# A change to a kernel

A Trainium2 kernel in raw Bass. Each change is traced through the code before it is run; then its result is given, and at the end why.

## The inputs

From the reference program:

~~~python
kernel_name = 'mk_vit_tower_d1_tok_img256_2c0ea5'
~~~

The reference program's inputs, by name, type and shape:

~~~text
x: float32 [4, 64, 512, 64]
L0_tok_W: float32 [256, 1152]
L0_attn_W_qkv: float32 [256, 768]
L0_attn_b_qkv: float32 [768]
L0_attn_W_out: float32 [256, 256]
L0_attn_b_out: float32 [256]
L0_ffn_router_w: float32 [8, 256]
L0_ffn_w1: float32 [8, 256, 256]
L0_ffn_b1: float32 [8, 256]
L0_ffn_w2: float32 [8, 256, 256]
L0_ffn_b2: float32 [8, 256]
~~~

## The kernel

This version passes the check below. Parts that the changes do not touch are left out, as marked.

~~~python
from contextlib import ExitStack
import concourse.bass as bass
from concourse import mybir
F32 = mybir.dt.float32
F32R = mybir.dt.float32r
F16 = mybir.dt.float16
U32 = mybir.dt.uint32
ALU = mybir.AluOpType
ACT = mybir.ActivationFunctionType
AX = mybir.AxisListType
ds = bass.ds
P = 128
B, C, T, V = 4, 64, 512, 64
D = 256
E = 8
# ... lines 16 to 18 left out
TILES = NT // P
CHUNK_TILES = 4
CHUNKS = TILES // CHUNK_TILES
CT = CHUNK_TILES * P
KC = C * PATCH // P
# ... lines 24 to 26 left out
DC = D // P
FREQ = [(0, f) for f in range(PATCH // 2 + 1)] + [(1, f) for f in range(1, PATCH // 2)]
KW = len(FREQ) * C // P
WS = 64.0
KS = 256.0
EPS_LN, EPS_DIV, EPS_NORM = 1e-5, 1e-7, 1e-12
BLOCK = 256
# ... lines 34 to 39 left out
def build(nc, a, out):
    ctx = ExitStack()
    with ctx:
        def sb(name, shape, dt):
            return ctx.enter_context(nc.sbuf_tensor(name, shape, dt))
        def sem(name):
            return ctx.enter_context(nc.semaphore(name))
# ... lines 47 to 51 left out
        w_q = sb("w_q", [P, 2, DC, D], F16)
        w_vo = sb("w_vo", [P, 2, DC, D], F16)
        w_vo32 = sb("w_vo32", [P, DC, D], F32)
        w_r = sb("w_r", [P, 2, DC, E], F16)
        w_1 = sb("w_1", [P, 2, E, DC, D], F16)
        w_2 = sb("w_2", [P, 2, E, DC, D], F16)
        bvo = sb("bvo", [P, D], F32)
        row_k = sb("row_k", [P, D], F16)
        row_o = sb("row_o", [P, D], F16)
# ... lines 61 to 67 stand in the diff
        zeros = sb("zeros", [P, D + 2], F16)
        ident = sb("ident", [P, P], F32)
        ident16 = sb("ident16", [P, P], F16)
        earlier = sb("earlier", [P, P], F16)
        ones16 = sb("ones16", [P, P], F16)
# ... lines 73 to 98 left out
        q2 = view(0, 1024).rearrange("p (c t) -> p c t", c=DC)
        q4 = view(1024, 1024).rearrange("p (c t) -> p c t", c=DC)
        q4s = view(2048, 512)
        xn2_32 = view(2560, 1024).rearrange("p (t d) -> p t d", t=4)
        xn2 = view(3584, 2048, F16).rearrange("p (t d) -> p t d", t=8)
# ... lines 104 to 107 left out
        q2_hi = x_hi[:, 1, 0:1024].rearrange("p (c t) -> p c t", c=DC)
        q2_lo = x_lo[:, 1, 0:1024].rearrange("p (c t) -> p c t", c=DC)
        q4_hi = x_hi[:, 1, 1024:1536]
        q4_lo = x_lo[:, 1, 1024:1536]
        xg = [view(512 * n, 512, F16).rearrange("p (h d) -> p h d", h=2) for n in range(UC)]
        xT = [view(1536 + 512 * n, 512, F16).rearrange("p (c t) -> p c t", c=4) for n in range(UC)]
        g32 = [view(3072 + 512 * n, 512) for n in range(UC)]
        g_hi = [view(4608 + 512 * n, 256, F16) for n in range(UC)]
        g_lo = [view(4864 + 512 * n, 256, F16) for n in range(UC)]
        yg = [[view(512 * n + 256 * s, 256) for s in range(2)] for n in range(4)]
        mixed = [view(2048 + 256 * n, 256) for n in range(4)]
        summed = [view(3072 + 256 * n, 256) for n in range(4)]
        st = sb("st", [P, 4, 6], F32)
# ... lines 121 to 140 stand in the diff
        slot_u = sb("slot_u", [P, 4, 2], U32)
        slots = sb("slots", [P, TILES, 2], F32)
        e_all = sb("e_all", [P, TILES, 2], F32)
        rows_at = sb("rows_at", [P, TILES, 2], U32)
        e_shift = sb("e_shift", [P, E], F32)
# ... lines 146 to 164 left out
        bank = [ctx.enter_context(nc.psum_tensor(f"bank{n}", [P, 512], F32)) for n in range(8)]
        def half(n, s):
            return bank[n][:, D * s:D * s + D]
        phase_end, waited = sem("phase_end"), sem("waited")
        coef_made, w_made, w_kept = sem("coef_made"), sem("w_made"), sem("w_kept")
        loaded = sem("loaded")
        loaded2 = sem("loaded2")
        x_in = [sem(f"x_in{q}") for q in range(4)]
        x_hi_done, x_lo_done = sem("x_hi_done"), sem("x_lo_done")
        h_made, h_kept = sem("h_made"), sem("h_kept")
        var_made, sd_made = sem("var_made"), sem("sd_made")
        xn_made, xn_hi_made, xn_lo_made = sem("xn_made"), sem("xn_hi_made"), sem("xn_lo_made")
        xn_turned, xnT_hi_made, xnT_lo_made = sem("xn_turned"), sem("xnT_hi_made"), sem("xnT_lo_made")
        k_made, k2_made, k_scaled = sem("k_made"), sem("k2_made"), sem("k_scaled")
# ... lines 179 to 191 stand in the diff
            sem("xn2_turned"), sem("xn2T_made"), sem("logits_made"), sem("logits_read"))
# ... lines 193 to 198 stand in the diff
        xg_in = [sem(f"xg_in{n}") for n in range(UC)]
        xg_turned, xT_made = sem("xg_turned"), sem("xT_made")
        up_made, gelu_made, g_hi_made, g_split = sem("up_made"), sem("gelu_made"), sem("g_hi_made"), sem("g_split")
        down_made, y_made = sem("down_made"), sem("y_made")
        y_stored = [sem(f"y_stored{n}") for n in range(UC)]
        slot_copied = sem("slot_copied")
        y_in = [sem(f"y_in{n}") for n in range(4)]
        out_made = sem("out_made")
        out_stored = [sem(f"out_stored{n}") for n in range(4)]
# ... lines 208 to 212 left out
        def settled(eng):
            eng.sem_inc(waited, 1)
        def three(eng, o, hi, lo, w_hi, w_lo, first, last, free=False):
            eng.matmul(o, hi, w_hi, start=first, stop=False, skip_group_check=free)
            eng.matmul(o, lo, w_hi, start=False, stop=False, skip_group_check=free)
            return eng.matmul(o, hi, w_lo, start=False, stop=last, skip_group_check=free)
# ... lines 219 to 226 left out
        def run_c(eng, step, last):
            for n in range(2 * UC):
                step(n, n)
            with eng.Fori(2, NBLOCKS // UC) as it:
                for n in range(UC):
                    step(it * UC + n, 2 * UC + n)
            for n in range(NBLOCKS, last):
# ... lines 234 to 241 stand in the diff
        LAST_B = TILES + 8
        block = ctx.enter_context(nc.Block())
        @block.sync
        def _(sp):
            def load(o, i):
# ... lines 247 to 274 left out
            with sp.Fori(0, B) as b:
                with sp.Fori(0, CHUNKS) as c:
                    for q in range(4):
                        sp.wait_ge(x_hi_done, 4 * (b * CHUNKS + c) + q + 1)
                        sp.wait_ge(x_lo_done, 4 * (b * CHUNKS + c) + q + 1)
# ... lines 280 to 282 left out
                def store_rows(i, n):
                    sp.wait_ge(xn2_hi_made, b * TILES + i + 1)
                    sp.wait_ge(xn2_lo_made, b * TILES + i + 1)
                    sp.dma_start(xn2_rows[ds(i * P, P), :], xn2[:, n % 8, :])\
                      .then_inc(xn2_stored[n % 8], 16)
# ... lines 288 to 309 left out
        def _(pe):
# ... lines 311 to 317 left out
            for k in range(KC):
                for q in range(KW):
                    mm = pe.matmul(half(k // 2, k % 2), f_c[:, q, k, :], f_w[:, q, :], start=q == 0, stop=q == KW - 1)
                if k % 2:
                    mm.then_inc(w_made, 1)
            for d in range(DC):
                for c in range(DC):
                    mm = pe.matmul(half(4, d), w_vT_f[:, c, d * P:d * P + P], w_out_f[:, c, :], start=c == 0, stop=c == 1)
            mm.then_inc(w_made, 1)
            for c in range(DC):
                mm = pe.matmul(half(5, 0), bv_b[:, c, :], w_out_f[:, c, :], start=c == 0, stop=c == 1)
# ... lines 329 to 331 left out
            with pe.Fori(0, B) as b:
# ... lines 333 to 335 left out
                def step_a(i, n):
                    g = b * TILES + i
                    if n < TILES:
# ... lines 339 to 345 left out
                        for k in range(KC):
                            at = k % 4 * XQ + (2 * s + k // 4) * V
                            hi, lo = x_hi[:, par, at:at + P], x_lo[:, par, at:at + P]
                            mm = three(pe, o, hi, lo, w_tok[:, 0, k, :], w_tok[:, 1, k, :], k == 0, k == KC - 1)
                        mm.then_inc(h_made, 1)
                    if 4 <= n < TILES + 4:
# ... lines 352 to 355 left out
                        for d in range(DC):
                            mm = pe.transpose(half((2, 7)[n % 2], 0)[:, d * P:d * P + P], xn32[:, n % 4, d * P:d * P + P],
                                              ident[:, :])
                        mm.then_inc(xn_turned, 1)
                    if 5 <= n < TILES + 5:
# ... lines 361 to 366 left out
                        for d in range(DC):
                            hi, lo = [xnT[:, x, d, ds((i - 5) * P, P)] for x in range(2)]
                            three(pe, o, hi, lo, w_k[:, 0, d, :], w_k[:, 1, d, :], d == 0, False)
                        pe.matmul(o, first2[:, :], row_k[:, :], start=False, stop=True).then_inc(k_made, 1)
                    if n >= 6:
# ... lines 372 to 374 left out
                        for c in range(DC):
                            hi, lo = [k[:, s, c * P:c * P + P] for k in (k2_hi, k2_lo)]
                            mm = three(pe, bank[4 + c][:, 0:D + 1], hi, lo, xn_hi[:, r, 0:D + 1], xn_lo[:, r, 0:D + 1],
                                       False, n == TILES + 5, free=True)
                        mm.then_inc(kx_added, 1)
                run(pe, step_a, LAST_A)
                all_meet(pe, 3 + 4 * b)
                def queries(first, before):
                    pe.wait_ge(q2_made, before)
                    for f in range(DC):
                        for d in range(DC):
                            hi, lo = [xnT[:, x, d, ds(first * P, CT)] for x in range(2)]
                            w_hi, w_lo = [w_q[:, x, d, f * P:f * P + P] for x in range(2)]
                            mm = three(pe, bank[6 + f][:, :], w_hi, w_lo, hi, lo, d == 0, d == 1)
                    mm.then_inc(q_made, 1)
                queries(0, b * CHUNKS)
                pe.wait_ge(kx_kept, b + 1)
                for c in range(DC):
                    for d in range(DC):
                        mm = pe.transpose(bank[0][:, d * D + c * P:d * D + c * P + P], kxs[:, c, d * P:d * P + P],
                                          ident[:, :])
                mm.then_inc(kx_turned, 1)
                for c in range(DC):
                    mm = pe.matmul(bank[2][:, 2 * c:2 * c + 2], k4acc[:, c * P:c * P + P], ones32[:, :], start=True, stop=True)
                mm.then_inc(norms_made, 1)
                pe.wait_ge(kxT_kept, b + 1)
                for c in range(DC):
                    for d in range(DC):
                        mm = pe.matmul(half(1, c), kxT[:, d * D + c * P:d * D + c * P + P], w_vo32[:, d, :],
                                       start=d == 0, stop=d == 1)
                mm.then_inc(m_summed, 1)
                pe.wait_ge(m_ready, b + 1)
                def step_b(i, n):
# ... lines 408 to 429 stand in the diff
                        for d in range(DC):
                            hi, lo = [xnT[:, x, d, ds(i * P, P)] for x in range(2)]
                            three(pe, o, hi, lo, w_vo[:, 0, d, :], w_vo[:, 1, d, :], d == 0, False)
# ... lines 433 to 442 stand in the diff
                        mm.then_inc(xn2_turned, 1)
# ... lines 444 to 451 stand in the diff
                            mm = three(pe, o, hi, lo, w_r[:, 0, d, :], w_r[:, 1, d, :], d == 0, d == 1)
                        mm.then_inc(logits_made, 1)
                    if n >= TILES and n % 4 == 3:
                        pe.wait_ge(p2_used, (b + 1) * TILES)
# ... lines 456 to 470 stand in the diff
                    mm = pe.transpose(bank[7][:, hh * P:hh * P + P], ids_rows32[:, hh * P:hh * P + P], ident[:, :])
                mm.then_inc(ids_turned, 1)
                pe.wait_ge(blocks_made, b + 1)
                def turn(i, n):
                    if n >= UC or not isinstance(i, int):
# ... lines 476 to 481 left out
                    for hh in range(2):
                        for x in range(4):
                            mm = pe.transpose(o[:, x * BLOCK + hh * P:x * BLOCK + hh * P + P],
                                              xg[n % UC][:, hh, x * P:x * P + P], ident16[:, :])
                    mm.then_inc(xg_turned, 1)
                def expert(i):
                    return pe.value_load(blk_e[0:1, ds(i, 1)], min_val=0, max_val=E - 1)
                def up(i, n, e):
# ... lines 490 to 493 left out
                    for f in range(DC):
                        for d in range(DC):
                            w_hi, w_lo = [w_1[:, x, ds(e, 1), d, f * P:f * P + P].rearrange("p o n -> p (o n)")
                                          for x in range(2)]
                            mm = three(pe, half(1 + s, f), w_hi, w_lo, xT[s][:, d, :], xT[s][:, 2 + d, :],
                                       d == 0, d == 1)
                    mm.then_inc(up_made, 1)
                def down(i, n, e):
# ... lines 502 to 505 left out
                    for hh in range(2):
                        o = half(4 + s, hh)
                        for f in range(DC):
                            hi, lo = [x[s][:, f * BLOCK + hh * P:f * BLOCK + hh * P + P] for x in (g_hi, g_lo)]
                            w_hi, w_lo = [w_2[:, x, ds(e, 1), f, :].rearrange("p o n -> p (o n)") for x in range(2)]
                            three(pe, o, hi, lo, w_hi, w_lo, f == 0, False)
                        mm = pe.matmul(o, first2[:, :], row_2[:, ds(e, 1), :].rearrange("p o n -> p (o n)"),
                                       start=False, stop=True)
                    mm.then_inc(down_made, 1)
# ... lines 515 to 527 left out
        def _(act):
            act.wait_ge(loaded, 16 * SETUP_LOADS)
            for k in range(KC):
                act.wait_ge(w_made, k // 2 + 1)
                ins = act.activation(w_tok[:, 0, k, :], half(k // 2, k % 2), ACT.Copy)
# ... lines 533 to 543 left out
            for q in range(4):
                act.wait_ge(x_in[q], 16)
                act.activation(x_hi[:, 0, q * XQ:(q + 1) * XQ], x_raw[:, q, :], ACT.Copy).then_inc(x_hi_done, 1)
            all_meet(act, 2)
            with act.Fori(0, B) as b:
                def step_a(i, n):
# ... lines 550 to 556 left out
                    if 4 <= n < TILES + 4:
                        t = g - 4
                        act.wait_ge(xn_turned, t + 1)
                        act.activation(xnT[:, 0, :, ds((i - 4) * P, P)],
                                       half((2, 7)[n % 2], 0).rearrange("p (c t) -> p c t", c=DC), ACT.Copy).then_inc(xnT_hi_made, 1)
# ... lines 562 to 565 left out
                    if 5 <= n < TILES + 5:
# ... lines 567 to 575 left out
                        act.activation(k2_hi[:, s, :], k2[:, s, :], ACT.Copy, scale=k_scale[:, s:s + 1]).then_inc(k2_hi_made, 1)
                        if n >= 7:
                            act.wait_ge(k4_added, t - 1)
                        act.activation(k4[:, s, :], k2[:, s, :], ACT.Square, scale=k_scale[:, s:s + 1]).then_inc(k4_made, 1)
                    if n % 4 == 3 and n < TILES:
                        act.wait_ge(var_made, chunk_of(b, i, n) + 1)
                        act.activation(sd[:, :], mv[:, :, 1], ACT.Sqrt, bias=eps_ln[:, 0:1]).then_inc(sd_made, 1)
                        for s in range(4):
                            act.wait_ge(xn_made, g - 3 + s + 1)
                            if n >= 8:
                                act.wait_ge(kx_added, g - 3 + s - 7)
# ... lines 587 to 637 stand in the diff
                act.wait_ge(blocks_made, b + 1)
                settled(act)
                def step_c(i, n):
                    if n < NBLOCKS:
                        s = n % UC
                        e = act.value_load(blk_e[0:1, ds(i, 1)], min_val=0, max_val=E - 1)
# ... lines 644 to 646 left out
                        for f in range(DC):
                            ins = act.activation(g32[s][:, f * BLOCK:f * BLOCK + BLOCK], half(1 + s, f), ACT.Gelu,
                                                 scale=1.0 / WS,
                                                 bias=col_1[:, ds(e, 1), f:f + 1].rearrange("p o n -> p (o n)"))
                        ins.then_inc(gelu_made, 1)
                    if n >= 1:
                        s = (n - 1) % UC
                        act.wait_ge(down_made, b * NBLOCKS + i - 1 + 1)
                        act.activation(g32[s][:, :], bank[4 + s][:, :], ACT.Copy, scale=1.0 / WS).then_inc(y_made, 1)
# ... lines 656 to 659 left out
        def _(dve):
            f_c = xnT[:].rearrange("p a c t -> p (a c t)").bitcast(F32)
            coef = x_raw[:, 0, 128:256]
            pair = x_raw[:, 0, 256:320]
            dve.memset(ones_r[:, :].bitcast(F32), 1.0)
            dve.memset(ones32[:, :], 1.0)
# ... lines 666 to 674 stand in the diff
            for c in range(DC):
                dve.tensor_copy(x_raw[:, 2, c * P:c * P + P], bv_col[:, 2 + c:3 + c].to_broadcast([P, P]))
            dve.tensor_tensor(f_c.rearrange("p (n c) -> p n c", c=C),
                              coef.unsqueeze(2).to_broadcast([P, P, C]),
                              pair.unsqueeze(1).to_broadcast([P, P, C]), ALU.mult).then_inc(coef_made, 1)
            dve.tensor_copy(ident16[:, :], ident[:, :])
            dve.tensor_copy(earlier[:, :], x_raw[:, 0, 0:P])
            dve.tensor_scalar(first2[:, :], ones16[:, :], pick[:, 0:1], None, ALU.mult)
            dve.drain()
            dve.scalar_tensor_tensor(out=first2[:, :], in0=ones16[:, :], scalar=pick[:, 1:2], in1=first2[:, :],
                                     op0=ALU.mult, op1=ALU.add)
            w_qkv = scr[:, 2048:3584].rearrange("p (c n) -> p c n", c=DC)
# ... lines 687 to 693 stand in the diff
                    dve.tensor_reduce(means[:, 2 * x + c:2 * x + c + 1], w_qkv[:, c, x * D:x * D + D], AX.X, ALU.add)
                dve.tensor_reduce(means[:, 4 + x:5 + x], b_qkv[:, x * D:x * D + D], AX.X, ALU.add)
            dve.drain()
            dve.tensor_scalar(means[:, 0:6], means[:, 0:6], 1.0 / D, None, ALU.mult)
            dve.drain()
# ... lines 699 to 753 left out
            def layernorm(stats_n, sem_var, sem_sd, wait_sd):
                dve.drain()
                for s in range(4):
                    ins = dve.bn_aggr(mv[:, s, :], st[:, s, :])
                ins.then_inc(sem_var, 1)
                dve.wait_ge(sem_sd, wait_sd)
                dve.reciprocal(rstd[:, :], sd[:, :])
                dve.drain()
            with dve.Fori(0, B) as b:
                def step_a(i, n):
                    g = b * TILES + i
                    if 4 <= n < TILES + 4:
                        t = g - 4
                        dve.wait_ge(xnT_hi_made, t + 1)
                        dve.tensor_tensor(xnT[:, 1, :, ds((i - 4) * P, P)],
                                          half((2, 7)[n % 2], 0).rearrange("p (c t) -> p c t", c=DC),
                                          xnT[:, 0, :, ds((i - 4) * P, P)], ALU.subtract).then_inc(xnT_lo_made, 1)
                    if n < TILES:
                        q, par = n % 4, n // 4 % 2
                        dve.wait_ge(x_hi_done, 4 * chunk_of(b, i, n) + 4 + q + 1)
# ... lines 774 to 778 left out
                    if 5 <= n < TILES + 5:
# ... lines 780 to 785 left out
                        dve.reciprocal(k_scale[:, s:s + 1], k_eps[:, :]).then_inc(k_scaled, 1)
                        dve.wait_ge(k2_hi_made, t + 1)
                        dve.scalar_tensor_tensor(out=k2_lo[:, s, :], in0=k2[:, s, :], scalar=k_scale[:, s:s + 1],
                                                 in1=k2_hi[:, s, :], op0=ALU.mult, op1=ALU.subtract).then_inc(k2_lo_made, 1)
                    if n % 4 == 3 and n < TILES:
                        layernorm(n, var_made, sd_made, chunk_of(b, i, n) + 1)
                        for s in range(4):
# ... lines 793 to 795 left out
                            dve.tensor_scalar(xn32[:, s, :], h[:, ds(i - 3 + s, 1), :].rearrange("p o d -> p (o d)"),
                                              mv[:, s, 0:1], rstd[:, s:s + 1], ALU.subtract, ALU.mult).then_inc(xn_made, 1)
                        for s in range(4):
                            dve.wait_ge(xn_hi_made, g - 3 + s + 1)
                            dve.tensor_tensor(xn_lo[:, (n - 3 + s) % 8, 0:D], xn32[:, s, :], xn_hi[:, (n - 3 + s) % 8, 0:D],
                                              ALU.subtract).then_inc(xn_lo_made, 1)
                dve.memset(xn_hi[:, :, D:D + 1], 1.0)
# ... lines 803 to 821 stand in the diff
                dve.reciprocal(minv[:, 0, :], minv[:, 1, :])
                dve.drain()
                dve.tensor_scalar(minv[:, 1, :], minv[:, 0, :], 1.0 / (KS * float(NT) ** 0.5), None, ALU.mult)
                dve.wait_ge(m_summed, b + 1)
                for c in range(DC):
                    dve.scalar_tensor_tensor(out=m32[:, c, :], in0=bvo[:, :], scalar=kxs[:, c, D:D + 1], in1=half(1, c),
                                             op0=ALU.mult, op1=ALU.add)
                dve.drain()
                for c in range(DC):
                    dve.tensor_scalar(m_at[:, 0, c, 0:D], m32[:, c, :], minv[:, 1, c:c + 1], None, ALU.mult)
                dve.drain()
                for c in range(DC):
# ... lines 834 to 904 stand in the diff
                        dve.tensor_reduce(slot_f[:, :, :], hot_pos[:, :, :, :], AX.X, ALU.add)
                        dve.drain()
                        dve.wait_ge(ids_stored, 128 * G)
                        dve.tensor_copy(slots[:, ds(i - 11, 4), :], slot_f[:, :, :])
# ... lines 909 to 931 stand in the diff
                dve.drain()
                dve.tensor_tensor(cmp_t[:, :, :], cnt[:, :].unsqueeze(2).to_broadcast([P, E, REGION]),
                                  thr[:, :].unsqueeze(1).to_broadcast([P, E, REGION]), ALU.is_gt)
                dve.drain()
                dve.tensor_reduce(n_blk[:, :], cmp_t[:, :, :], AX.X, ALU.add)
                dve.drain()
                dve.tensor_tensor(cum_m[:, :, :], n_blk[:, :].unsqueeze(1).to_broadcast([P, E, E]), upto[:, :, :], ALU.mult)
# ... lines 939 to 1142 left out
    ins = {k: nc.dram_tensor(k + "_in", v.shape, F32, kind="ExternalInput").ap() for k, v in arrays.items()}
# ... lines 1144 to 1148 left out
~~~

## The check

Each version is built for the chip and then run in the instruction-level simulator with its race detector on. The run must end, and the outputs must be finite and agree with the reference within bounds. A version can fail by a data race, a semaphore race, a deadlock, NaN or inf, wrong values, a read of memory that it has not written, or a refusal by the build. The simulator fills memory that was never written with NaN and refuses most reads of bytes that still belong to an earlier tile.

## Change 1, to the kernel above

~~~diff
--- before.py
+++ after.py
@@ -61,7 +61,7 @@
         row_2 = sb("row_2", [P, E, D], F16)
         col_q = sb("col_q", [P, DC], F32)
         col_1 = sb("col_1", [P, E, DC], F32)
-        m_at = sb("m_at", [P, 2, DC, D + 2], F32R)
+        m_at = sb("m_at", [P, 2, DC, D], F32R)
         ones_r = sb("ones_r", [P, 2], F32R)
         ones32 = sb("ones32", [P, 2], F32)
         first2 = sb("first2", [P, P], F16)
@@ -121,20 +121,23 @@
         mv = sb("mv", [P, 4, 2], F32)
         sd = sb("sd", [P, 4], F32)
         rstd = sb("rstd", [P, 4], F32)
-        add_by = sb("add_by", [P, 2, 4], F32)
+        norm_by = sb("norm_by", [P, 2, 4], F32)
         k2s = sb("k2s", [P, 2], F32)
         k_eps = sb("k_eps", [P, 1], F32)
         k_scale = sb("k_scale", [P, 2], F32)
-        q_n = sb("q_n", [P, 2], F32)
-        r_tmp = sb("r_tmp", [P, 2, 5], F32)
+        q_n = sb("q_n", [P, 4], F32)
+        q_guard = sb("q_guard", [P, 4], F32)
+        r_q = sb("r_q", [P, 4], F32)
+        w_means = sb("w_means", [P, 6], F32)
         att = sb("att", [P, 2, D], F32)
         top = sb("top", [P, 4, 8], F32)
         top_i = sb("top_i", [P, 4, 8], U32)
-        e_f = sb("e_f", [P, 4, 2], F32)
         gap = sb("gap", [P, TILES], F32)
+        e_now = sb("e_now", [P, 4, 2], F32)
         hot = sb("hot", [P, 4, 2, E], F32)
         sel = sb("sel", [P, 4, E], F16)
-        before = sb("before", [P, 5, E], F16)
+        chunk_sel = sb("chunk_sel", [P, E], F32)
+        before = sb("before", [P, E], F16)
         pos = sb("pos", [P, 4, E], F32)
         hot_pos = sb("hot_pos", [P, 4, 2, E], F32)
         slot_f = sb("slot_f", [P, 4, 2], F32)
@@ -179,13 +182,14 @@
         k2_hi_made, k2_lo_made, k4_made = sem("k2_hi_made"), sem("k2_lo_made"), sem("k4_made")
         k4_added, kx_added = sem("k4_added"), sem("kx_added")
         q_made, q2_made, q4_made, q4_summed = sem("q_made"), sem("q2_made"), sem("q4_made"), sem("q4_summed")
-        q2_split, q4_hi_made, q4_split = sem("q2_split"), sem("q4_hi_made"), sem("q4_split")
+        q2_hi_made, q2_split, q4_hi_made, q4_split = sem("q2_hi_made"), sem("q2_split"), sem("q4_hi_made"), sem("q4_split")
+        s4_made = sem("s4_made")
         kx_kept, kx_turned, kxT_kept = sem("kx_kept"), sem("kx_turned"), sem("kxT_kept")
         norms_made, norms_rooted, m_summed, m_ready = (
             sem("norms_made"), sem("norms_rooted"), sem("m_summed"), sem("m_ready"))
         p2_made, p1_made, q_rooted = sem("p2_made"), sem("p1_made"), sem("q_rooted")
         p2_used, p1_used = sem("p2_used"), sem("p1_used")
-        var2_made, sd2_made = sem("var2_made"), sem("sd2_made")
+        var2_made, sd2_made, rstd2_made, h_added = sem("var2_made"), sem("sd2_made"), sem("rstd2_made"), sem("h_added")
         xn2_made, xn2_hi_made, xn2_lo_made = sem("xn2_made"), sem("xn2_hi_made"), sem("xn2_lo_made")
         xn2_stored = [sem(f"xn2_stored{n}") for n in range(8)]
         xn2_turned, xn2T_made, logits_made, logits_read = (
@@ -193,6 +197,7 @@
         sel_made, ranks_made, slots_made, ids_stored = (
             sem("sel_made"), sem("ranks_made"), sem("slots_made"), sem("ids_stored"))
         counts_made, exp_made, blocks_made = sem("counts_made"), sem("exp_made"), sem("blocks_made")
+        before_made = sem("before_made")
         block_rows_made, ids_in, ids_read, ids_turned, ids_kept = (
             sem("block_rows_made"), sem("ids_in"), sem("ids_read"), sem("ids_turned"), sem("ids_kept"))
         ids_copied = sem("ids_copied")
@@ -234,8 +239,6 @@
                 step(n, n)
         def chunk_of(b, i, n):
             return b * CHUNKS + i // 4
-        def stored_before(b, i, n):
-            return 16 * (b * (TILES // 8)) + 16 * (i // 8)
         def quarter_in(b, i, n):
             return 16 * (chunk_of(b, i, n) + 2)
         LAST_A = TILES + 6
@@ -408,22 +411,27 @@
                     g = b * TILES + i
                     if n < TILES:
                         s, u = n % 4, n % 2
-                        if s == 0 and n + 4 < TILES:
-                            queries(i + 4, step_chunk(b, i) + 1)
                         if s == 0:
+                            if n + 4 < TILES:
+                                queries(i + 4, step_chunk(b, i) + 1)
+                            pe.wait_ge(q4_split, step_chunk(b, i) + 1)
+                            if n >= 8:
+                                pe.wait_ge(xn2T_made, g - 5)
+                            for t in range(4):
+                                o = bank[4][:, D + 2 * t:D + 2 * t + 2]
+                                pe.matmul(o, q4_hi[:, t * P:t * P + P], ones_r[:, :], start=True, stop=False)
+                                mm = pe.matmul(o, q4_lo[:, t * P:t * P + P], ones_r[:, :], start=False, stop=True)
+                            mm.then_inc(s4_made, 1)
                             pe.wait_ge(q2_split, step_chunk(b, i) + 1)
-                            pe.wait_ge(q4_split, step_chunk(b, i) + 1)
                         if n >= 2:
                             pe.wait_ge(p2_used, g - 1)
-                        o = bank[1 + u][:, 0:D + 2]
+                        if n >= 11 and s == 3:
+                            ranks(b, i, u)
+                        o = half(1 + u, 0)
                         for c in range(DC):
                             hi, lo = [q[:, c, s * P:s * P + P] for q in (q2_hi, q2_lo)]
-                            three(pe, o, hi, lo, m_at[:, 0, c, :], m_at[:, 1, c, :], c == 0, c == 1)
-                        if n >= 11 and s == 3:
-                            ranks(b, i, u)
-                        o = bank[1 + u][:, 260:262]
-                        pe.matmul(o, q4_hi[:, s * P:s * P + P], ones_r[:, :], start=True, stop=False)
-                        pe.matmul(o, q4_lo[:, s * P:s * P + P], ones_r[:, :], start=False, stop=True).then_inc(p2_made, 1)
+                            mm = three(pe, o, hi, lo, m_at[:, 0, c, :], m_at[:, 1, c, :], c == 0, c == 1)
+                        mm.then_inc(p2_made, 1)
                         if n >= 2:
                             pe.wait_ge(p1_used, g - 1)
                         o = half(3 * u, 0)
@@ -433,10 +441,11 @@
                         pe.matmul(o, first2[:, :], row_o[:, :], start=False, stop=True).then_inc(p1_made, 1)
                     if 5 <= n < TILES + 5:
                         t, s = g - 5, (n - 5) % 2
-                        pe.wait_ge(xn2_hi_made, t + 1)
                         pe.wait_ge(xn2_lo_made, t + 1)
                         if n >= 6:
                             pe.wait_ge(xn2T_made, t)
+                        if n < TILES and n % 4 == 0:
+                            pe.wait_ge(q_rooted, step_chunk(b, i) + 1)
                         o = half(4, 0).bitcast(F16)
                         for x in range(4):
                             mm = pe.transpose(o[:, x * P:x * P + P], xn2[:, (n - 5) % 8, x * P:x * P + P], ident16[:, :])
@@ -444,8 +453,8 @@
                     if 6 <= n < TILES + 6:
                         t, s, r = g - 6, (n - 6) % 2, (n - 6) % 4
                         pe.wait_ge(xn2T_made, t + 1)
-                        if n >= 7:
-                            pe.wait_ge(logits_read, t)
+                        if n >= 10 and r == 0:
+                            pe.wait_ge(logits_read, b * CHUNKS + (i - 10) // 4 + 1)
                         o = bank[5][:, E * r:E * r + E]
                         for d in range(DC):
                             hi, lo = [xn2T[:, s, (2 * x + d) * P:(2 * x + d) * P + P] for x in range(2)]
@@ -456,15 +465,19 @@
                         ranks(b, i, n % 2)
                 def ranks(b, i, u):
                     pe.wait_ge(sel_made, b * CHUNKS + (i - 11) // 4 + 1)
-                    o = bank[1 + u][:, 264:264 + 4 * E]
-                    pe.matmul(o, earlier[:, :], sel[:].rearrange("p t e -> p (t e)"), start=True, stop=False)
-                    pe.matmul(o, ones16[:, :], before[:, 0:4, :].rearrange("p t e -> p (t e)"), start=False, stop=True)\
+                    pe.wait_ge(before_made, b * CHUNKS + (i - 11) // 4)
+                    o = bank[1 + u][:, D:D + 4 * E].rearrange("p (t e) -> p t e", e=E)
+                    pe.matmul(o, earlier[:, :], sel[:, :, :], start=True, stop=False)
+                    for t in range(3):
+                        pe.matmul(o[:, t + 1:4, :], ones16[:, :], sel[:, t, :].unsqueeze(1).to_broadcast([P, 3 - t, E]),
+                                  start=False, stop=False)
+                    pe.matmul(o, ones16[:, :], before[:, :].unsqueeze(1).to_broadcast([P, 4, E]), start=False, stop=True)\
                       .then_inc(ranks_made, 1)
                 def step_chunk(b, i):
                     return b * CHUNKS + i // 4
                 run(pe, step_b, LAST_B, TILES - 8)
-                pe.wait_ge(sel_made, (b + 1) * CHUNKS)
-                pe.matmul(bank[5][:, 0:E], ones16[:, :], before[:, 4, :], start=True, stop=True).then_inc(counts_made, 1)
+                pe.wait_ge(before_made, (b + 1) * CHUNKS)
+                pe.matmul(bank[5][:, 0:E], ones16[:, :], before[:, :], start=True, stop=True).then_inc(counts_made, 1)
                 all_meet(pe, 4 + 4 * b)
                 pe.wait_ge(ids_read, b + 1)
                 for hh in range(2):
@@ -587,51 +600,70 @@
                             act.activation(xn_hi[:, (n - 3 + s) % 8, 0:D], xn32[:, s, :], ACT.Copy).then_inc(xn_hi_made, 1)
                 run(act, step_a, LAST_A)
                 all_meet(act, 3 + 4 * b)
-                def squares(G, c):
+                def squares(G):
                     act.wait_ge(q_made, G + 1)
+                    act.wait_ge(q2_split, G)
                     for f in range(DC):
                         ins = act.activation(q2[:, f, :], bank[6 + f][:, :], ACT.Square, scale=1.0 / WS, bias=col_q[:, f:f + 1])
                     ins.then_inc(q2_made, 1)
-                    act.drain()
+                    act.wait_ge(q2_made, G + 1)
                     act.activation(q4[:].rearrange("p c t -> p (c t)"), q2[:].rearrange("p c t -> p (c t)"), ACT.Square)\
                        .then_inc(q4_made, 1)
-                def high_parts(G):
-                    act.wait_ge(p2_made, G * 4)
-                    act.activation(q2_hi, q2[:], ACT.Copy).then_inc(q4_hi_made, 1)
+                def q4_high(G):
+                    act.wait_ge(s4_made, G)
                     act.wait_ge(q4_summed, G + 1)
                     act.activation(q4_hi, q4s[:], ACT.Copy).then_inc(q4_hi_made, 1)
-                squares(b * CHUNKS, 0)
+                def q2_high(G):
+                    act.wait_ge(p2_made, G * 4)
+                    act.activation(q2_hi, q2[:], ACT.Copy).then_inc(q2_hi_made, 1)
+                squares(b * CHUNKS)
                 act.wait_ge(kx_turned, b + 1)
                 act.activation(kxT[:], bank[0][:, :], ACT.Copy).then_inc(kxT_kept, 1)
                 act.wait_ge(norms_made, b + 1)
                 act.activation(minv[:, 0, :], bank[2][:, 0:4:2], ACT.Sqrt).then_inc(norms_rooted, 1)
-                high_parts(b * CHUNKS)
+                q4_high(b * CHUNKS)
+                q2_high(b * CHUNKS)
                 def step_b(i, n):
                     g = b * TILES + i
-                    if n < TILES:
-                        u = n % 2
-                        act.wait_ge(p2_made, g + 1)
-                        if n >= 2:
-                            act.wait_ge(p2_used, g - 1)
-                        act.activation(q_n[:, u:u + 1], bank[1 + u][:, 260:261], ACT.Sqrt).then_inc(q_rooted, 1)
-                        if n % 4 == 3 and n + 4 < TILES + 0:
-                            squares(chunk_of(b, i, n) + 1, 0)
-                            high_parts(chunk_of(b, i, n) + 1)
+                    def normalise():
+                        t, s = g - 4, n % 4
+                        hi_ = h[:, ds(i - 4, 1), :].rearrange("p o d -> p (o d)")
+                        if n >= 8:
+                            act.wait_ge(xn2_lo_made, t - 3)
+                        settled(act)
+                        act.activation(xn2_32[:, s, :], hi_, ACT.Identity, scale=rstd[:, s:s + 1],
+                                       bias=norm_by[:, 1, s:s + 1]).then_inc(xn2_made, 1)
+                        if n >= 8:
+                            act.wait_ge(xn2_stored[(n - 4) % 8], 16 * (b * (TILES // 8)) + 16 * ((i - 4) // 8))
+                            settled(act)
+                        act.activation(hi_, hi_, ACT.Identity, scale=norm_by[:, 0, s:s + 1], bias=norm_by[:, 1, s:s + 1])\
+                           .then_inc(h_added, 1)
+                        act.wait_ge(xn2_made, t + 1)
+                        act.activation(xn2[:, (n - 4) % 8, 0:D], xn2_32[:, s, :], ACT.Copy).then_inc(xn2_hi_made, 1)
+                    if n < TILES and n % 4 == 0:
+                        act.wait_ge(s4_made, chunk_of(b, i, n) + 1)
+                        if n >= 4:
+                            act.wait_ge(p2_used, g - 3)
+                        act.activation(q_n[:, :], bank[4][:, D:D + 8:2], ACT.Sqrt).then_inc(q_rooted, 1)
+                    if 4 <= n < TILES + 4 and n % 4 != 0:
+                        normalise()
+                    if n % 4 == 1 and n + 4 < TILES + 1:
+                        squares(chunk_of(b, i, n) + 1)
+                    if n % 4 == 2 and n + 4 < TILES + 2:
+                        q4_high(chunk_of(b, i, n) + 1)
+                    if n % 4 == 3 and n + 4 < TILES + 3:
+                        q2_high(chunk_of(b, i, n) + 1)
                     if 5 <= n < TILES + 5:
                         t, s = g - 5, (n - 5) % 2
                         act.wait_ge(xn2_turned, t + 1)
                         if n >= 7:
                             act.wait_ge(logits_made, t - 1)
                         act.activation(xn2T[:, s, :], half(4, 0).bitcast(F16), ACT.Copy).then_inc(xn2T_made, 1)
-                    if n % 4 == 3 and n < TILES:
-                        act.wait_ge(var2_made, chunk_of(b, i, n) + 1)
+                    if n % 4 == 0 and 4 <= n < TILES + 4:
+                        act.wait_ge(var2_made, chunk_of(b, i, n))
                         act.activation(sd[:, :], mv[:, :, 1], ACT.Sqrt, bias=eps_ln[:, 0:1]).then_inc(sd2_made, 1)
-                        for s in range(4):
-                            act.wait_ge(xn2_made, g - 3 + s + 1)
-                            if n >= 8:
-                                act.wait_ge(xn2_stored[(n - 3 + s) % 8], stored_before(b, i, n))
-                                act.wait_ge(xn2_turned, g - 3 + s - 7)
-                            act.activation(xn2[:, (n - 3 + s) % 8, 0:D], xn2_32[:, s, :], ACT.Copy).then_inc(xn2_hi_made, 1)
+                        act.wait_ge(rstd2_made, chunk_of(b, i, n))
+                        normalise()
                 run(act, step_b, LAST_B, TILES - 8)
                 all_meet(act, 4 + 4 * b)
                 act.activation(gate[:, 0, :], gap[:, :], ACT.Exp, scale=-1.0 / WS).then_inc(exp_made, 1)
@@ -666,9 +698,6 @@
             dve.memset(ones16[:, :], 1.0)
             dve.memset(zeros[:, :], 0.0)
             dve.memset(eps_ln[:, :], EPS_LN)
-            dve.memset(m_at[:, 0, :, D:D + 1].bitcast(F32), 1.0)
-            dve.memset(m_at[:, 0, :, D + 1:D + 2].bitcast(F32), 0.0)
-            dve.memset(m_at[:, 1, :, D:D + 2].bitcast(F32), 0.0)
             dve.drain()
             dve.wait_ge(loaded, 16 * SETUP_LOADS)
             bv_col = scr[:, 5648:5652]
@@ -687,7 +716,7 @@
             w_r32 = scr[:, 4608:4624].rearrange("p (c n) -> p c n", c=DC)
             b_qkv = scr[:, 4624:5392]
             b_out = scr[:, 5392:5648]
-            means = r_tmp[:].rearrange("p a b -> p (a b)")
+            means = w_means
             tmp = x_raw[:, 1, 0:D]
             for x in range(2):
                 for c in range(DC):
@@ -803,19 +832,21 @@
                 dve.memset(xn_lo[:, :, D:D + 1], 0.0)
                 run(dve, step_a, LAST_A)
                 all_meet(dve, 3 + 4 * b)
-                def split_queries(G):
-                    dve.wait_ge(q4_hi_made, 2 * G + 1)
-                    dve.tensor_tensor(q2_lo, q2[:], q2_hi.bitcast(F32), ALU.subtract).then_inc(q2_split, 1)
+                def sum_q4(G):
                     dve.wait_ge(q4_made, G + 1)
                     dve.tensor_tensor(q4s[:], q4[:, 0, :], q4[:, 1, :], ALU.add).then_inc(q4_summed, 1)
-                    dve.wait_ge(q4_hi_made, 2 * G + 2)
+                def q4_low(G):
+                    dve.wait_ge(q4_hi_made, G + 1)
                     dve.tensor_tensor(q4_lo, q4s[:], q4_hi.bitcast(F32), ALU.subtract).then_inc(q4_split, 1)
+                def q2_low(G):
+                    dve.wait_ge(q2_hi_made, G + 1)
+                    dve.tensor_tensor(q2_lo, q2[:], q2_hi.bitcast(F32), ALU.subtract).then_inc(q2_split, 1)
                 for c in range(DC):
                     ins = dve.tensor_copy(kxs[:, c, :], bank[4 + c][:, 0:D + 1])
                 ins.then_inc(kx_kept, 1)
-                dve.memset(before[:, 4, :], 0.0)
+                dve.memset(before[:, :], 0.0)
                 dve.tensor_copy(ids_f[:, :], ids_0[:, :])
-                split_queries(b * CHUNKS)
+                sum_q4(b * CHUNKS)
                 dve.wait_ge(norms_rooted, b + 1)
                 dve.tensor_scalar(minv[:, 1, :], minv[:, 0, :], 1.0 / KS, EPS_NORM, ALU.mult, ALU.max)
                 dve.drain()
@@ -834,71 +865,72 @@
                     ins = dve.scalar_tensor_tensor(out=m_at[:, 1, c, 0:D], in0=m32[:, c, :], scalar=minv[:, 1, c:c + 1],
                                                    in1=m_at[:, 0, c, 0:D].bitcast(F32), op0=ALU.mult, op1=ALU.subtract)
                 ins.then_inc(m_ready, 1)
+                q4_low(b * CHUNKS)
+                q2_low(b * CHUNKS)
                 def places_at(b, i, u):
                     dve.wait_ge(ranks_made, b * CHUNKS + (i - 11) // 4 + 1)
-                    dve.tensor_tensor(pos[:, :, :], bank[1 + u][:, 264:264 + 4 * E].rearrange("p (t e) -> p t e", e=E),
+                    dve.tensor_tensor(pos[:, :, :], bank[1 + u][:, D:D + 4 * E].rearrange("p (t e) -> p t e", e=E),
                                       region0[:, :].unsqueeze(1).to_broadcast([P, 4, E]), ALU.add)
                 def step_b(i, n):
                     g = b * TILES + i
-                    if n < TILES:
-                        u = n % 2
-                        dve.wait_ge(q_rooted, g + 1)
-                        p2 = bank[1 + u]
-                        if n >= 11 and n % 4 == 3:
-                            places_at(b, i, u)
-                        dve.tensor_scalar(r_tmp[:, u, 0:1], p2[:, D:D + 1], EPS_DIV, None, ALU.add)
+                    if 5 <= n < TILES + 5:
+                        t = g - 5
+                        dve.wait_ge(xn2_hi_made, t + 1)
+                        dve.tensor_tensor(xn2[:, (n - 5) % 8, D:2 * D], xn2_32[:, (n - 5) % 4, :], xn2[:, (n - 5) % 8, 0:D],
+                                          ALU.subtract).then_inc(xn2_lo_made, 1)
+                    if n % 4 == 2 and n + 4 < TILES + 2:
+                        sum_q4(chunk_of(b, i, n) + 1)
+                    if n % 4 == 3 and n + 4 < TILES + 3:
+                        q4_low(chunk_of(b, i, n) + 1)
+                    if n < TILES and n % 4 == 0:
+                        dve.wait_ge(q_rooted, chunk_of(b, i, n) + 1)
+                        dve.tensor_scalar(q_guard[:, :], q_n[:, :], EPS_NORM * EPS_DIV, None, ALU.max)
                         dve.drain()
-                        dve.reciprocal(r_tmp[:, u, 1:2], r_tmp[:, u, 0:1])
+                        dve.reciprocal(r_q[:, :], q_guard[:, :])
                         dve.drain()
-                        dve.tensor_scalar(r_tmp[:, u, 2:3], q_n[:, u:u + 1], r_tmp[:, u, 1:2], EPS_NORM, ALU.mult, ALU.max)
+                    if n % 4 == 2 and n >= 10:
+                        G = b * CHUNKS + (i - 10) // 4
+                        dve.wait_ge(logits_made, 4 * G + 4)
+                        settled(dve)
+                        for s in range(4):
+                            dve.max(top[:, s, :], bank[5][:, E * s:E * s + E])
                         dve.drain()
-                        dve.reciprocal(r_tmp[:, u, 3:4], r_tmp[:, u, 2:3])
+                        for s in range(4):
+                            ins = dve.max_index(top_i[:, s, :], top[:, s, :], bank[5][:, E * s:E * s + E])
+                        ins.then_inc(logits_read, 1)
+                        dve.tensor_tensor(gap[:, ds(i - 10, 4)], top[:, :, 0], top[:, :, 1], ALU.subtract)
                         dve.drain()
-                        dve.tensor_scalar(r_tmp[:, u, 4:5], r_tmp[:, u, 3:4], r_tmp[:, u, 1:2], None, ALU.mult)
-                        dve.drain()
-                        hi_ = h[:, ds(i, 1), :].rearrange("p o d -> p (o d)")
-                        dve.scalar_tensor_tensor(out=att[:, u, :], in0=p2[:, 0:D], scalar=r_tmp[:, u, 4:5], in1=hi_,
-                                                 op0=ALU.mult, op1=ALU.add).then_inc(p2_used, 1)
-                        dve.drain()
-                        dve.wait_ge(p1_made, g + 1)
-                        dve.scalar_tensor_tensor(out=hi_, in0=half(3 * u, 0), scalar=1.0 / WS, in1=att[:, u, :],
-                                                 op0=ALU.mult, op1=ALU.add).then_inc(p1_used, 1)
-                        dve.drain()
-                        dve.bn_stats(st[:, n % 4, :], hi_)
-                        if n % 4 == 3 and n + 4 < TILES + 0:
-                            split_queries(chunk_of(b, i, n) + 1)
-                    if 6 <= n < TILES + 6:
-                        t, s = g - 6, (n - 6) % 4
-                        dve.wait_ge(logits_made, t + 1)
-                        o = bank[5][:, E * s:E * s + E]
-                        settled(dve)
-                        dve.max(top[:, s, :], o)
-                        dve.drain()
-                        dve.max_index(top_i[:, s, :], top[:, s, :], o).then_inc(logits_read, 1)
-                    if n >= 9 and n % 4 == 1:
-                        dve.drain()
-                        dve.tensor_tensor(gap[:, ds(i - 9, 4)], top[:, :, 0], top[:, :, 1], ALU.subtract)
-                        dve.tensor_copy(e_f[:, :, :], top_i[:, :, 0:2])
-                        dve.tensor_copy(e_all[:, ds(i - 9, 4), :], top_i[:, :, 0:2])
-                        dve.tensor_copy(before[:, 0, :], before[:, 4, :])
+                        dve.tensor_copy(e_all[:, ds(i - 10, 4), :], top_i[:, :, 0:2])
+                        dve.tensor_copy(e_now[:, :, :], top_i[:, :, 0:2])
                         dve.drain()
                         dve.tensor_tensor(hot[:].rearrange("p t s e -> p (t s) e"),
                                           iota_e[:, :].unsqueeze(1).to_broadcast([P, 8, E]),
-                                          e_f[:].rearrange("p t s -> p (t s)").unsqueeze(2).to_broadcast([P, 8, E]),
+                                          e_now[:].rearrange("p t s -> p (t s)").unsqueeze(2).to_broadcast([P, 8, E]),
                                           ALU.is_equal)
                         dve.drain()
-                        dve.tensor_tensor(sel[:, :, :], hot[:, :, 0, :], hot[:, :, 1, :], ALU.add)
-                        dve.drain()
-                        for s in range(4):
-                            ins = dve.tensor_tensor(before[:, s + 1, :], before[:, s, :], sel[:, s, :], ALU.add)
-                            if s < 3:
-                                dve.drain()
-                        ins.then_inc(sel_made, 1)
-                    if n >= 11 and n % 4 == 3:
-                        G = chunk_of(b, i - 8, n)
+                        dve.tensor_tensor(sel[:, :, :], hot[:, :, 0, :], hot[:, :, 1, :], ALU.add).then_inc(sel_made, 1)
+                    if n < TILES:
+                        u = n % 2
+                        dve.wait_ge(p2_made, g + 1)
+                        if n % 4 == 3 and n >= 11:
+                            places_at(b, i, u)
+                        dve.scalar_tensor_tensor(out=att[:, u, :], in0=half(1 + u, 0), scalar=r_q[:, n % 4:n % 4 + 1],
+                                                 in1=h[:, ds(i, 1), :].rearrange("p o d -> p (o d)"),
+                                                 op0=ALU.mult, op1=ALU.add).then_inc(p2_used, 1)
+                    if 1 <= n <= TILES:
+                        u = (n - 1) % 2
+                        hi_ = h[:, ds(i - 1, 1), :].rearrange("p o d -> p (o d)")
+                        dve.wait_ge(p1_made, g)
+                        dve.wait_ge(p2_used, g)
+                        dve.scalar_tensor_tensor(out=hi_, in0=half(3 * u, 0), scalar=1.0 / WS, in1=att[:, u, :],
+                                                 op0=ALU.mult, op1=ALU.add).then_inc(p1_used, 1)
+                    if n % 4 == 3 and n >= 11:
+                        G = b * CHUNKS + (i - 11) // 4
                         if n >= TILES:
                             places_at(b, i, n % 2)
+                        dve.tensor_reduce(chunk_sel[:, :], sel[:].rearrange("p t e -> p e t"), AX.X, ALU.add)
                         dve.drain()
+                        dve.tensor_tensor(before[:, :], before[:, :], chunk_sel[:, :], ALU.add).then_inc(before_made, 1)
                         dve.tensor_tensor(hot_pos[:, :, :, :], hot[:, :, :, :],
                                           pos[:, :, :].unsqueeze(2).to_broadcast([P, 4, 2, E]), ALU.mult)
                         dve.drain()
@@ -909,23 +941,20 @@
                         dve.tensor_copy(id_u[:, :], ids_f[:, :])
                         dve.tensor_copy(slot_u[:, :, :], slot_f[:, :, :]).then_inc(slots_made, 1)
                         dve.tensor_scalar(ids_f[:, :], ids_f[:, :], float(CT), None, ALU.add)
-                    if n % 4 == 3 and n < TILES:
-                        layernorm(n, var2_made, sd2_made, chunk_of(b, i, n) + 1)
-                        for s in range(4):
-                            if n >= 4:
-                                dve.wait_ge(xn2_hi_made, g - 3 + s - 3)
-                            dve.tensor_scalar(xn2_32[:, s, :], h[:, ds(i - 3 + s, 1), :].rearrange("p o d -> p (o d)"),
-                                              mv[:, s, 0:1], rstd[:, s:s + 1], ALU.subtract, ALU.mult).then_inc(xn2_made, 1)
-                        for s in range(4):
-                            dve.wait_ge(xn2_hi_made, g - 3 + s + 1)
-                            dve.tensor_tensor(xn2[:, (n - 3 + s) % 8, D:2 * D], xn2_32[:, s, :], xn2[:, (n - 3 + s) % 8, 0:D],
-                                              ALU.subtract).then_inc(xn2_lo_made, 1)
-                        dve.tensor_scalar(add_by[:, 0, :], rstd[:, :], 1.0, None, ALU.add)
-                        dve.tensor_tensor(add_by[:, 1, :], mv[:, :, 0], rstd[:, :], ALU.mult)
-                        dve.drain()
-                        for s in range(4):
-                            hi_ = h[:, ds(i - 3 + s, 1), :].rearrange("p o d -> p (o d)")
-                            dve.tensor_scalar(hi_, hi_, add_by[:, 0, s:s + 1], add_by[:, 1, s:s + 1], ALU.mult, ALU.subtract)
+                    if 1 <= n <= TILES:
+                        dve.wait_ge(p1_used, g)
+                        settled(dve)
+                        dve.bn_stats(st[:, (n - 1) % 4, :], hi_)
+                    if n % 4 == 0 and 4 <= n <= TILES:
+                        if n >= 8:
+                            dve.wait_ge(h_added, g - 4)
+                            settled(dve)
+                        layernorm(n, var2_made, sd2_made, chunk_of(b, i, n))
+                        dve.tensor_scalar(norm_by[:, 0, :], rstd[:, :], 1.0, None, ALU.add)
+                        dve.scalar_tensor_tensor(out=norm_by[:, 1, :], in0=mv[:, :, 0], scalar=-1.0, in1=rstd[:, :],
+                                                 op0=ALU.mult, op1=ALU.mult).then_inc(rstd2_made, 1)
+                    if n % 4 == 3 and n + 4 < TILES + 3:
+                        q2_low(chunk_of(b, i, n) + 1)
                 run(dve, step_b, LAST_B, TILES - 8)
                 all_meet(dve, 4 + 4 * b)
                 dve.tensor_copy(cnt[:, :], bank[5][:, 0:E])
~~~

### Trace

1. Hunks in order.
- `m_at` shrinks from D+2 to D columns; `q_n`, `q_guard`, `r_q` become four wide; `norm_by`, `w_means`, `e_now`, `chunk_sel` are new; `before` becomes [P, E].
- New semaphores: `q2_hi_made`, `s4_made`, `rstd2_made`, `h_added`, `before_made`; `stored_before` goes.
- PE: four norm sums go to bank 4 columns 256..263 once per chunk; p2 uses 256 columns; ranks move to column 256 and accumulate by sub-slices; `logits_read` counts chunks; counts read `before`.
- ACT: `squares`, `q4_high`, `q2_high` are spread over steps; `normalise` takes over xn2 and the h update.
- DVE: top-k runs once per chunk, p1 is added one step later, layernorm runs at n%4==0; the `m_at` memsets go and `means` becomes `w_means`.

2. Arithmetic of the query norm. The old factor was r/max(q_n·r, EPS_NORM) with r = 1/(sum+EPS_DIV), which is 1/q_n whenever the clamp is idle. The new one is `q_n` clamped at 1e-19, then reciprocal. The sum column in p2 is no longer needed, so dropping two `m_at` columns loses nothing. All D columns are written before `m_ready`. The result agrees.

3. Bank 4 is shared by s4, the xn2 transposes and two ACT reads. Can PE write while ACT reads?
- n=0: kxs was copied out and PE waited `kx_kept`.
- n=4: PE waits `q4_split` 2 (b=0). DVE increments that at n=3, after its own `q_rooted` 1 wait at n=0, so ACT's read of chunk 0 is over.
- n=5: the first transpose has no `q_rooted` wait. It waits `xn2_lo_made` 1, which DVE posts at n=5, after waiting `q_rooted` 2 at n=4. Ordered.
- n=8: s4 waits `xn2T_made` 3, and tiles 0..2 are all that were turned by n=7. The transposes then wait `q_rooted` 3.
- n=12: `xn2T_made` 7, tiles 0..6. Same result.
Each s4 pair opens and finishes before the next start, and a start clears bits, not data (the Trainium skill, PSUM page), so the four results survive. ACT reads 256, 258, 260, 262, the first column of each pair.

4. Query buffers, chunk G to G+1. PE queries at n=0 wait `q2_made` G+1. ACT `squares(G+1)` at n=1 waits `q_made` G+2 and `q2_split` G+1, so DVE has finished with q2 and, earlier in its order, with q4. DVE `sum_q4` at n=2 waits `q4_made`. ACT `q4_high` at n=2 waits `s4_made` G+1 and `q4_summed`. DVE `q4_low` opens n=3; PE's s4 at n=4 needs it. ACT `q2_high` at n=3 waits `p2_made` 4(G+1), so PE has read all of the old q2_hi and q2_lo; DVE `q2_low` ends n=3. The last refill is at n=TILES-7, TILES-6 and TILES-5: each bound excludes the next chunk. The pre-loop order (`sum_q4`, norms, `q4_low`, `q2_low`) meets ACT's order without a cycle.

5. `q_n` and `r_q`. ACT at n=4 waits `p2_used` g-3, so tile g-4 has been used, and DVE read `q_n` before that. DVE drains between max, reciprocal and use. Closed.

6. p2/p1 delay. At n, DVE needs `p1_made` g (tile n-1), then self-waits `p2_used` g so that att is complete. PE at n=2 needs `p1_used` 1, which DVE gives at n=1. att slots alternate, and the slot read at n is rewritten at n+1, after DVE's self-wait `p1_used` g at n. `bn_stats` self-waits `p1_used` g. No loop of waits.

7. Layernorm at n=4: slots 0..3 of st are filled by n=1..4. `chunk_of(b,4)` is 1 past the batch base, matching `var2_made`, `sd2_made`, `rstd2_made`. At n=8 DVE waits `h_added` 4, given by ACT at n=4..7, so rstd and norm_by are free. ACT at n=8 waits `var2_made` 2 while DVE needs `p2_made` 9 and `p1_made` 8 from PE, whose step 8 needs `q2_split` (DVE n=7) and, later, `q_rooted` (ACT's first act). No cycle. n=TILES runs the last one. The second norm_by operation carries the increment; the first precedes it in the strict FIFO.

8. `normalise`. xn2 = h·rstd − mean·rstd, and h·(rstd+1) − mean·rstd = h + xn2, as before. Slot n%4 of xn2_32: `xn2_lo_made` t-3 covers tile t-4. The removed `xn2_turned` wait for slot t-8: ACT itself waited `xn2_turned` for that tile while copying xn2T at an earlier step. The stored count at i=12 is one store of slot 0, right. PE's dropped `xn2_hi_made` wait is implied by DVE's wait before `xn2_lo`. ACT waits its own `xn2_made` before reading xn2_32.

9. Logits. At n=10 DVE waits `logits_made` 4 (tile 3, PE n=9). PE at n=10 waits `logits_read` 1 before rewriting region 0. DVE reaches that read after `xn2_lo` and `sum_q4`, both fed by ACT n=9; PE's transpose in n=10 needs `xn2_lo_made` 6, which DVE posts first. The last reads are n=TILES+2 and TILES+6, inside LAST_B. top, top_i and e_now have drains between.

10. Ranks. n=11: `sel_made` 1 comes from DVE n=10, and `before_made` 0 passes. The first matmul starts all 32 columns; t=0,1,2 add to o[1:4], o[2:4], o[3:4]; `before` adds to all. That is the prefix by tile plus earlier chunks. Bank 2 was freed by `p2_used` g-1. p2 then starts in the same bank after ranks are complete, and DVE reads both after `p2_made`. For n=TILES+3 and TILES+7 bank 2 is free by `p2_used`, and the former pos read precedes the `sel_made` that the latter waits for.
Is `before` updated while PE reads it? DVE passes `ranks_made` in `places_at` first. Is sel complete before `tensor_reduce`? `ranks_made` implies it too. chunk_sel is F32 and drained. The final count waits for all `before_made`, so it includes the last chunk, and bank 5 has been read.
Whether a group check dislikes sub-slices inside an open group is not printed; the Trainium skill gives only the bit rule, under which the additions are right.

11. Remaining operands. Identity takes [P,1] scale and bias. att has one PSUM input. `w_means` has six columns, and index 5 is the highest printed. Uses of removed names in left-out lines cannot be checked.

12. Weighing: no printed access is left unordered, no wait lacks its increment, and the mathematics holds. The riskiest new access is PE's reuse of bank 4 for s4 beside ACT reads; `pe.wait_ge(xn2T_made, g - 5)` and `pe.wait_ge(q_rooted, step_chunk(b, i) + 1)` close it. The residual risk is the sub-slice accumulation and unseen lines. The forecast is a pass.

Verdict before the run: it passes the check (chance of passing: 80 in 100).

### Result

The version passed the check.

## Why change 1 passed

A near version failed with a data race:

~~~text
RaceCondition: Single-core race (core 0)
WRITE(before) without proper synchronization with prior op READ(before) which is PE instruction #2267, but this WRITE is only synchronized with PE instructions through #2266.
Prior Instruction I-2967 :  PE Matmult wait:S[sel_made]>=R[PE_tmp_2964] out=[dt.float32@bank5_set:[[512, 128], [1, 8]]] in=[dt.float16@before_set:[[8, 128], [1, 8]], dt.float16@ones16_set:[[128, 128], [1, 128]]] start_tensor_calc=True stop_tensor_calc=True tile_size=(128, 128) tile_position=(0, 0)  update:S[counts_made]++1
[cut]
~~~

From that version to this one:

~~~diff
--- before.py
+++ after.py
@@ -198,4 +198,5 @@
             sem("sel_made"), sem("ranks_made"), sem("slots_made"), sem("ids_stored"))
         counts_made, exp_made, blocks_made = sem("counts_made"), sem("exp_made"), sem("blocks_made")
+        before_made = sem("before_made")
         block_rows_made, ids_in, ids_read, ids_turned, ids_kept = (
             sem("block_rows_made"), sem("ids_in"), sem("ids_read"), sem("ids_turned"), sem("ids_kept"))
@@ -465,4 +466,5 @@
                 def ranks(b, i, u):
                     pe.wait_ge(sel_made, b * CHUNKS + (i - 11) // 4 + 1)
+                    pe.wait_ge(before_made, b * CHUNKS + (i - 11) // 4)
                     o = bank[1 + u][:, D:D + 4 * E].rearrange("p (t e) -> p t e", e=E)
                     pe.matmul(o, earlier[:, :], sel[:, :, :], start=True, stop=False)
@@ -475,5 +477,5 @@
                     return b * CHUNKS + i // 4
                 run(pe, step_b, LAST_B, TILES - 8)
-                pe.wait_ge(sel_made, (b + 1) * CHUNKS)
+                pe.wait_ge(before_made, (b + 1) * CHUNKS)
                 pe.matmul(bank[5][:, 0:E], ones16[:, :], before[:, :], start=True, stop=True).then_inc(counts_made, 1)
                 all_meet(pe, 4 + 4 * b)
@@ -929,5 +931,5 @@
                         dve.tensor_reduce(chunk_sel[:, :], sel[:].rearrange("p t e -> p e t"), AX.X, ALU.add)
                         dve.drain()
-                        dve.tensor_tensor(before[:, :], before[:, :], chunk_sel[:, :], ALU.add)
+                        dve.tensor_tensor(before[:, :], before[:, :], chunk_sel[:, :], ALU.add).then_inc(before_made, 1)
                         dve.tensor_tensor(hot_pos[:, :, :, :], hot[:, :, :, :],
                                           pos[:, :, :].unsqueeze(2).to_broadcast([P, 4, 2, E]), ALU.mult)
~~~

The easiest place to break was the shared tile `before`. DVE rewrites it after the last chunk's ranks, and PE reads it once more for the counts.

DVE posts `sel_made` at `n % 4 == 2`. It updates `before` only at `n % 4 == 3`, after `places_at` has waited `ranks_made`. The last pair is n=TILES+6 and n=TILES+7. A count that waits only `sel_made` can therefore start before the last add.

The near version did that: its message shows the bank 5 matmul with `wait:S[sel_made]`, and a WRITE(before) ordered only through PE #2266 while the read is #2267. Instruction #2266 is likely the last ranks matmul, the one that posts `ranks_made`.

Here the add carries `.then_inc(before_made, 1)`, and PE runs `pe.wait_ge(before_made, (b + 1) * CHUNKS)`. The adds at n=11, 15, ..., TILES+7 number CHUNKS per batch, so the wait opens only after the last one. The next batch's memset of `before` comes after `all_meet`.

The rule comes from the message: a write must be ordered with another engine's read of the same bytes. The overview skill page agrees that engines are ordered only by semaphores.

The trace in hindsight. Step 10 decided the case: "The final count waits for all before_made, so it includes the last chunk". It also saw that DVE passes `ranks_made` before touching `before`. Step 12 ranked bank 4 as riskiest, while the near run points at `before`; step 10 had already closed that.

Step 10's doubt about sub-slices inside an open group is settled for this builder and simulator by the pass. Step 11 left uses of removed names in unprinted lines open; the build and run met no such failure. None of this settles the chip, which was not run.

To carry over. When an accumulator's update is moved after the semaphore its reader used to wait on, check that every reader, the final one after the loop included, is ordered after that update, as PE is here by its wait on the increment the update carries.
